# Cross-attention decoder layers with routed experts and gated MLPs

A Trainium2 kernel in raw Bass, and a series of changes to it. Each change is traced through the code, then its result is given.

`attention` runs over groups of sequences: with `full` true there are 16 groups of 2 slots and 14 units, otherwise 8 groups of 4 slots and 2 units. The sync engine loads turned context into `raw` and natural context into `cn`, and the gpsimd engine splits `raw` into a high and a low half in `cxt`. The tensor engine forms scores in `ps_s` from split queries and split context; the vector engine takes maxima, the scalar engine exponentials, and the probabilities are transposed, summed against `cn`, normalised and projected. `steps` skews these stages over four later units, and the first groups and the tail are written out so that `live` can drop calls, and `later` waits, for units that do not exist. Semaphores order everything, with one `ctx_in`, `ctxt_in`, `high_made` and `low_made` per slot.

## The inputs

The reference program's inputs, by name, type and shape:

~~~text
x: float32 [32, 56, 128]
ctx_768: float32 [32, 1500, 96]
mask_BxS2_bf1: bool [32, 1500]
L0_xattn_Wq: float32 [128, 128]
L0_xattn_bq: float32 [128]
L0_xattn_Wkv: float32 [256, 96]
L0_xattn_bkv: float32 [256]
L0_xattn_Wo: float32 [128, 128]
L0_xattn_bo: float32 [128]
L0_ffn_gate_w: float32 [9, 128]
L0_ffn_dyn_gate_w: float32 [8, 64, 128]
L0_ffn_dyn_up_w: float32 [8, 64, 128]
L0_ffn_dyn_down_w: float32 [8, 128, 64]
L0_ffn_sh_gate_w: float32 [1, 256, 128]
L0_ffn_sh_up_w: float32 [1, 256, 128]
L0_ffn_sh_down_w: float32 [1, 128, 256]
L1_xattn_Wq: float32 [128, 1024]
L1_xattn_Wk: float32 [96, 1024]
L1_xattn_Wv: float32 [96, 1024]
L1_xattn_Wo: float32 [1024, 128]
L1_xattn_bo: float32 [128]
L1_ffn_router_w: float32 [4, 128, 4]
L1_ffn_router_b: float32 [4, 4]
L1_ffn_ln_g: float32 [4, 4, 128]
L1_ffn_ln_b: float32 [4, 4, 128]
L1_ffn_w1: float32 [4, 4, 128, 512]
L1_ffn_b1: float32 [4, 4, 512]
L1_ffn_w2: float32 [4, 4, 512, 128]
L1_ffn_b2: float32 [4, 4, 128]
L2_xattn_Wq: float32 [128, 128]
L2_xattn_Wk: float32 [96, 128]
L2_xattn_Wv: float32 [96, 128]
L2_xattn_Wo: float32 [128, 128]
L2_ffn_Wg: float32 [8, 128]
L2_ffn_W1: float32 [8, 256, 128]
L2_ffn_W2: float32 [8, 256, 128]
L2_ffn_W3: float32 [8, 128, 256]
L3_xattn_Wq: float32 [128, 128]
L3_xattn_bq: float32 [128]
L3_xattn_Wk: float32 [96, 128]
L3_xattn_bk: float32 [128]
L3_xattn_Wv: float32 [96, 128]
L3_xattn_bv: float32 [128]
L3_ffn_weight: float32 [128, 128]
L3_ffn_bias: float32 [128]
~~~

## The kernel

This version passes the check below. Parts that the changes do not touch are left out, as marked.

~~~python
from contextlib import ExitStack
import concourse.bass as bass
from concourse import mybir
F32 = mybir.dt.float32
F32R = mybir.dt.float32r
U8 = mybir.dt.uint8
U32 = mybir.dt.uint32
ALU = mybir.AluOpType
ACT = mybir.ActivationFunctionType
AX = mybir.AxisListType
P = 128
D = 128
B, L = 32, 56
S, C = 1500, 96
T = B * L
NT = T // P
KT, NK = 12, 125
BANKS, BK = 3, 500
GT = KT // BANKS
CR = C + 2
CO = C + 1
PAIR = 2 * L
NP = B // 2
TC = 448
NC = T // TC
BIG = 1.5 * 2.0 ** 127
EPS = 1e-5
HEADS = 16
CAP = 280
ONLY = None
ROUND = 12582912.0
class Stage:
# ... lines 33 to 39 left out
    def sb(self, name, shape, dt=F32):
        return self.ctx.enter_context(self.nc.sbuf_tensor(f"{self.name}_{name}", shape, dt))
    def ps(self, name, shape):
        return self.ctx.enter_context(self.nc.psum_tensor(f"{self.name}_{name}", shape, F32))
    def sem(self, name):
        self.sems.append(self.nc.alloc_semaphore(f"{self.name}_{name}"))
        return self.sems[-1]
def chain(eng, sem):
    count = [0]
    def link(ins):
        count[0] += 1
        ins.then_inc(sem, 1)
        eng.wait_ge(sem, count[0])
    return link
def constants(nc, g):
    with ExitStack() as ctx:
# ... lines 56 to 59 left out
        def _(dve):
            link = chain(dve, dved)
            link(dve.memset(g.ones[:], 1.0))
            link(dve.memset(g.zeros[:], 0.0))
            link(dve.memset(g.xnt[:, T:T + 2 * PAIR], 0.0))
            link(dve.memset(g.half[:], -0.5))
        @block.gpsimd
        def _(pool):
            pool.memset(g.ident[:], 0.0).then_inc(cleared, 1)
            pool.memset(g.tri[:], 1.0).then_inc(cleared, 1)
            pool.memset(g.hm8[:], 1.0).then_inc(cleared, 1)
            pool.memset(g.hm64[:], 1.0).then_inc(cleared, 1)
            picks = ((g.pick_f0, 12, 64), (g.pick_f1, ME, 128), (g.pick_f2, 8, 256))
            for tile, _, _ in picks:
                pool.memset(tile[:], 1.0).then_inc(cleared, 1)
            pool.iota(g.iota8[:], [[1, 8]], base=0, channel_multiplier=0,
                      allow_small_or_imprecise_dtypes=True).then_inc(cleared, 1)
            pool.wait_ge(cleared, 8)
            pool.affine_select(out=g.ident[:], in_=g.ident[:], compare_op=ALU.not_equal, fill=1.0, base=0,
                               pattern=[[-1, P]], channel_multiplier=1).then_inc(cleared, 1)
            pool.affine_select(out=g.tri[:], in_=g.tri[:], compare_op=ALU.is_ge, fill=0.0, base=0,
                               pattern=[[1, P]], channel_multiplier=-1).then_inc(cleared, 1)
            def band(tile, cols, width, n):
                pool.affine_select(out=tile, in_=tile, compare_op=ALU.is_ge, fill=0.0, base=0,
                                   pattern=[[-width, cols]], channel_multiplier=1).then_inc(cleared, 1)
                pool.wait_ge(cleared, n + 1)
                pool.affine_select(out=tile, in_=tile, compare_op=ALU.is_ge, fill=0.0, base=width - 1,
                                   pattern=[[width, cols]], channel_multiplier=-1).then_inc(cleared, 1)
            band(g.hm8[:], 16, 8, 10)
            band(g.hm64[:], 2, 64, 12)
            for tile, cols, width in picks:
                v = tile[:].rearrange("e (c w) -> e c w", w=width)
                pool.affine_select(out=v, in_=v, compare_op=ALU.is_equal, fill=0.0, base=0,
                                   pattern=[[-1, cols], [0, width]], channel_multiplier=1).then_inc(cleared, 1)
            pool.wait_ge(cleared, 17)
            pool.tensor_copy(g.pick_f0[:, 9 * 64:12 * 64].rearrange("e (c w) -> e c w", w=64),
                             g.pick_f0[:, 8 * 64:9 * 64].rearrange("e (c w) -> e c w", c=1).broadcast_to([9, 3, 64])
                             ).then_inc(cleared, 1)
            pool.wait_ge(cleared, 18)
def context_prep(nc, g, ctx_d, mask_d, ctx_t):
    with ExitStack() as ctx:
# ... lines 101 to 112 left out
        def _(sp):
            sp.dma_start(mask8[:], mask_d).then_inc(mask_in, 16)
            for h in range(2):
                sp.dma_start(nat[:, h, :, :].rearrange("p t c -> p (t c)"), ctx_v[:, h, :]).then_inc(loaded[h], 16)
            sp.wait_ge(mask_done, 2)
            sp.dma_start(ctx_t[:, C + 1, :], maskf[:]).then_inc(mask_out, 16)
            with sp.Fori(1, NP) as i:
                for h in range(2):
                    sp.wait_ge(turned, 6 * i - 3 + 3 * h - 0)
                    sp.dma_start(nat[:, h, :, :].rearrange("p t c -> p (t c)"),
                                 ctx_v[:, bass.ds(2 * i + h, 1), :].rearrange("p o c -> p (o c)")
                                 ).then_inc(loaded[h], 16)
            sp.wait_ge(mask_out, 16)
        @block.tensor
        def _(pe):
            def pair(i, first):
                for h in range(2):
                    pe.wait_ge(loaded[h], 16 * (i + 1))
                    for k in range(BANKS):
                        if not first:
                            pe.wait_ge(kept, 6 * i + 3 * h + k - 5)
                        for q in range(GT):
                            m = pe.transpose(ps[3 * h + k][0:C, q * NK:(q + 1) * NK], nat[:, h, k * GT + q, :],
                                             g.ident[0:NK, 0:NK])
                        m.then_inc(turned, 1)
            pair(0, True)
            with pe.Fori(1, NP) as i:
                pair(i, False)
        @block.vector
        def _(dve):
# ... lines 143 to 148 left out
            dve.tensor_scalar(maskf[:], maskf[:], BIG, None, ALU.mult).then_inc(mask_done, 1)
            def pair(i, first):
                for h in range(2):
                    for k in range(BANKS):
# ... lines 153 to 160 left out
        def _(act):
            act.wait_ge(ones, 1)
            with act.Fori(0, NP) as i:
                for h in range(2):
                    act.wait_ge(kept, 6 * i + 3 * h + 3)
                    act.dma_start(ctx_t[bass.ds(2 * i + h, 1), 0:CO, :].rearrange("o r s -> (o r) s"), tr[:, h, :]
                                  ).then_inc(stored[h], 16)
            for h in range(2):
                act.wait_ge(stored[h], 16 * NP)
def renorm(nc, g, name, base, addt=None, scale=None, raw_t=None, norm=True):
    with ExitStack() as ctx:
# ... lines 172 to 203 left out
        def _(dve):
            link = chain(dve, dved)
            for n, a, b in groups:
# ... lines 207 to 209 left out
                if addt is not None:
                    dve.wait_ge(turned, n + 1)
                    dve.tensor_tensor(v, v, psa[n][:, 0:b - a, :], ALU.add).then_inc(based, 1)
                    dve.wait_ge(based, n + 1)
                if norm:
# ... lines 215 to 218 left out
                    link(dve.tensor_reduce(var[:, a:b], sq[:, a:b, :], AX.X, ALU.add))
                    dve.tensor_scalar(var[:, a:b], var[:, a:b], 1.0 / D, EPS, ALU.mult, ALU.add).then_inc(varred, 1)
            for n, a, b in groups if norm else ():
                dve.wait_ge(powed, n + 1)
                dve.tensor_tensor(g.xn[:, a:b, :], xc[:, a:b, :], bc(rstd, a, b), ALU.mult).then_inc(normed, 1)
        @block.gpsimd
        def _(pool):
            for n, a, b in groups if norm else ():
                pool.wait_ge(varred, n + 1)
                pool.tensor_tensor(rstd[:, a:b], var[:, a:b], g.half[:, a:b], ALU.pow).then_inc(powed, 1)
        @block.scalar
        def _(act):
            for n, a, b in groups if raw_t is not None else ():
                act.wait_ge(raw_turned, n + 1)
                act.activation(raw_t[:, a * P:b * P].rearrange("p (t c) -> p t c", c=P), psb[n][:, 0:b - a, :],
                               ACT.Copy).then_inc(raw_kept, 1)
            for n, a, b in groups if norm else ():
                act.wait_ge(back, n + 1)
                act.activation(g.xnt[:, a * P:b * P].rearrange("p (t c) -> p t c", c=P), psb[n][:, 0:b - a, :],
                               ACT.Copy).then_inc(kept, 1)
def attention(nc, g, name, ctx_d, ctx_t, heads, kc, scale, loads, turns, masked, q_bias, o_bias, mask_row, vo_direct):
    hc = heads // kc
    with ExitStack() as outer:
# ... lines 242 to 246 left out
        with ExitStack() as ctx:
# ... lines 248 to 276 left out
            def _(sp):
                sp.wait_ge(cleared, len(clears))
                for t, f, src in moves:
                    with nc.allow_non_contiguous_dma(reason="biases as columns"):
                        sp.dma_start(f(t), src).then_inc(loaded, 16)
                sp.wait_ge(loaded, 16 * len(moves))
            @block.tensor
            def _(pe):
                pe.wait_ge(loaded, 16 * len(moves))
                for n, (lhs, rhs, rows, cols, _, _) in enumerate(jobs):
                    if n >= 8:
                        pe.wait_ge(kept, n - 7)
                    if n == nturn:
                        pe.wait_ge(mixed, 1 if vo_direct else 2)
                    if rhs is None:
                        src = lhs()
                        k = src.shape[0]
                        m = pe.transpose(ps[n % 8][0:rows, 0:cols], src, g.ident[0:k, 0:k])
                    else:
                        m = pe.matmul(ps[n % 8][0:rows, 0:cols], lhs(), rhs(), start=True, stop=True)
                    m.then_inc(made, 1)
            @block.vector
            def _(dve):
# ... lines 300 to 304 left out
                for n, (_, _, rows, cols, dst, sc) in enumerate(jobs):
                    if n == nturn:
                        dve.wait_ge(kept, nturn) if nturn else None
                        dve.wait_ge(loaded, 16 * len(moves))
                        for q, (dst_w, src_w, w) in enumerate(((wkm, "wkT", CR), (wvm, "wvT", CO))):
                            if q == 1 and vo_direct:
                                continue
                            s4 = tile[src_w][:, :, :].rearrange("p k (o c) -> p k o c", o=1)
# ... lines 313 to 315 left out
                            else:
                                m4 = hm[:, 0:hc].rearrange("p (k h c) -> p k h c", k=1, c=1)
                                ins = dve.tensor_tensor(d4, s4.broadcast_to([P, kc, hc, w]),
                                                        m4.broadcast_to([P, kc, hc, w]), ALU.mult)
                            ins.then_inc(mixed, 1)
                    dve.wait_ge(made, n + 1)
# ... lines 322 to 324 left out
                    dve.tensor_scalar(out, src, sc, None, ALU.mult).then_inc(kept, 1)
        full = heads == HEADS
        gp = 1 if full else 2
        ng = NP // gp
        slots = 2 * gp
        nu = 2 * HEADS * L // P if full else gp
        total = nu * ng
        tg = gp * PAIR
        hq = min(heads, TC // PAIR)
        nq = heads // hq
        width = heads * L if full else P // 2
        with ExitStack() as ctx:
            st = Stage(nc, ctx, name + "m")
            raw = st.sb("raw", [CR, slots, S])
            cxt = st.sb("cxt", [CR, slots, 2, S], F32R)
            cn = st.sb("cn", [NK, slots, KT, CO])
            q32 = st.sb("q32", [CR, TC])
            qhi, qlo = (st.sb(n, [CR, slots, width if full else P], F32R) for n in ("qhi", "qlo"))
            prob = st.sb("prob", [P, 2, S])
            prob_t = st.sb("prob_t", [NK, 2, KT, P])
            bank_max, neg_max = st.sb("bank_max", [P, 2, BANKS]), st.sb("neg_max", [P, 2])
            den, on = st.sb("den", [P, 2]), st.sb("on", [P, 2, CO])
            on_t = st.sb("on_t", [CO, slots, width])
            ps_s = st.ps("ps_s", [P, BANKS, 512])
            ps_t = [st.ps(f"ps_t{n}", [P, 512]) for n in range(2)]
            ps_o, ps_r, ps_q = st.ps("ps_o", [P, 512]), st.ps("ps_r", [P, 512]), st.ps("ps_q", [P, 512])
            ctx_in = [st.sem(f"ctx_in{h}") for h in range(slots)]
            ctxt_in = [st.sem(f"ctxt_in{h}") for h in range(slots)]
            high_made = [st.sem(f"high_made{h}") for h in range(slots)]
            low_made = [st.sem(f"low_made{h}") for h in range(slots)]
            (ones_set, scored, bank_maxed, maxed, exped, turned, kept_dve, kept_act, summed, denned, normed,
             o_turned, o_kept, q_made, q_added, q_kept, projected, out_kept) = (st.sem(x) for x in (
                 "ones_set", "scored", "bank_maxed", "maxed", "exped", "turned", "kept_dve", "kept_act", "summed",
                 "denned", "normed", "o_turned", "o_kept", "q_made", "q_added", "q_kept", "projected", "out_kept"))
            ctx_v = ctx_d.rearrange("b (p t) c -> p b t c", t=KT)
            block = ctx.enter_context(nc.Block())
            def sequences(u):
                u %= nu
                return [u * slots // nu] if full else [2 * u, 2 * u + 1]
            def first_of(u):
                return not full or u % nu % (nu // 2) == 0
            def used(h):
                return (h + 1) * nu // 2 if full else h // 2 + 1
            peel = -(-4 // nu)
            behind = 1 + 3 // nu
            def steps(eng, step):
                for i in range(peel):
                    for u in range(nu):
                        step(i, u)
                with eng.Fori(peel, ng) as i:
                    for u in range(nu):
                        step(i, u)
                for u in range(4):
                    step(ng, u)
            def live(i, u, lag):
                return not isinstance(i, int) or 0 <= nu * i + u - lag < total
            def later(i, u, lag):
                return not isinstance(i, int) or nu * i + u - lag > 0
            @block.sync
            def _(sp):
                sp.wait_ge(ones_set, 3)
                def load(i, first):
                    for h in range(slots):
                        if not first:
                            sp.wait_ge(low_made[h], i)
                        sp.dma_start(raw[:, h, :], ctx_t[bass.ds(slots * i + h, 1), :, :].rearrange("o r s -> (o r) s")
                                     ).then_inc(ctxt_in[h], 16)
                    for h in range(slots):
                        if not first:
                            sp.wait_ge(summed, nu * i - nu + used(h))
                        sp.dma_start(cn[:, h, :, 0:C],
                                     ctx_v[:, bass.ds(slots * i + h, 1), :, :].rearrange("p o t c -> p (o t) c")
                                     ).then_inc(ctx_in[h], 16)
                load(0, True)
                with sp.Fori(1, ng) as i:
                    load(i, False)
                for h in range(slots):
                    sp.wait_ge(ctx_in[h], 16 * ng)
                    sp.wait_ge(ctxt_in[h], 16 * ng)
            @block.gpsimd
            def _(pool):
                def split(i, first):
                    for h in range(slots):
                        pool.wait_ge(ctxt_in[h], 16 * (i + 1))
                        if not first:
                            pool.wait_ge(scored, BANKS * (nu * i - nu + used(h)))
                        pool.tensor_copy(cxt[:, h, 0, :], raw[:, h, :]).then_inc(high_made[h], 1)
                        pool.wait_ge(high_made[h], i + 1)
                        pool.tensor_tensor(cxt[:, h, 1, :], raw[:, h, :], cxt[:, h, 0, :].bitcast(F32), ALU.subtract
                                           ).then_inc(low_made[h], 1)
                split(0, True)
                with pool.Fori(1, ng) as i:
                    split(i, False)
            @block.tensor
            def _(pe):
                def queries(i, q):
                    n = nq * i + q
                    if not isinstance(n, int) or n > 0:
                        pe.wait_ge(q_kept, n)
                    if q == 0 and (not isinstance(i, int) or i > behind):
                        pe.wait_ge(out_kept, i - behind)
                    for h in range(hq):
                        m = pe.matmul(ps_q[0:CR, h * tg:(h + 1) * tg], a_w[:, q * hq + h, :],
                                      g.xnt[:, bass.ds(i * tg, tg)], start=True, stop=True)
                    m.then_inc(q_made, 1)
                def scores(i, u):
                    v = nu * i + u
                    for h in sequences(u) if first_of(u) else ():
                        pe.wait_ge(low_made[h], i + 1)
                    if u == 0:
                        pe.wait_ge(q_kept, nq * (i + 1))
                    for k in range(BANKS):
                        if later(i, u, 0):
                            pe.wait_ge(exped, BANKS * (v - 1) + k + 1)
                        keys = slice(k * BK, (k + 1) * BK)
                        for h in sequences(u):
                            at = (slice(u * P - h * width, (u + 1) * P - h * width)) if full else slice(0, P)
                            for part, w in ((qhi, 0), (qhi, 1), (qlo, 0)):
                                m = pe.matmul(ps_s[:, k, 0:BK], part[:, h, at], cxt[:, h, w, keys],
                                              start=(part is qhi and w == 0 and h == sequences(u)[0]),
                                              stop=(part is qlo and h == sequences(u)[-1]))
                        m.then_inc(scored, 1)
                def turn(i, u, k):
                    v = nu * i + u
                    pe.wait_ge(exped, BANKS * v + k + 1)
                    if k < 2:
                        if later(i, u, 0):
                            pe.wait_ge(*((kept_dve, 2 * v) if k == 0 else (kept_act, v)))
                    else:
                        pe.wait_ge(kept_dve, 2 * v + 1)
                    for q in range(GT):
                        t = k * GT + q
                        m = pe.transpose(ps_t[(BANKS * u + k) % 2][0:NK, q * P:(q + 1) * P],
                                         prob[:, u % 2, t * NK:(t + 1) * NK], g.ident[:])
                    m.then_inc(turned, 1)
                def sums(i, u):
                    v = nu * i + u
                    pe.wait_ge(kept_dve, 2 * v + 2)
                    pe.wait_ge(kept_act, v + 1)
                    for h in sequences(u) if first_of(u) else ():
                        pe.wait_ge(ctx_in[h], 16 * (i + 1 + (u // nu)))
                    if later(i, u, 0):
                        pe.wait_ge(normed, v)
                    hs = sequences(u)
                    part = P // len(hs)
                    for n, h in enumerate(hs):
# ... lines 471 to 481 left out
                def project(i):
                    pe.wait_ge(o_kept, nu * (i + 1))
                    n = nq * (i + behind + 1)
                    pe.wait_ge(q_kept, min(n, nq * (ng + 1)) if isinstance(i, int) else n)
                    for h in range(heads):
                        m = pe.matmul(ps_q[:, 0:tg], vo[:, h, :], on_t[:, :, h * L:(h + 1) * L],
                                      start=(h == 0), stop=(h == heads - 1))
                    m.then_inc(projected, 1)
                def step(i, u):
                    if live(i, u, 0):
                        scores(i, u)
                    if live(i, u, 1):
                        turn(i, u - 1, 0)
                        turn(i, u - 1, 1)
                    if (u - 4) % nu == nu - 1 and live(i, u, 4):
                        project(i + (u - 4) // nu)
                    if live(i, u, 3):
                        o_turn(i, u - 3)
                    if live(i, u, 0) and u == nu - 1:
                        for q in range(nq):
                            queries(i + 1, q)
                    if live(i, u, 2):
                        sums(i, u - 2)
                    if live(i, u, 1):
                        turn(i, u - 1, 2)
                for q in range(nq):
                    queries(0, q)
                steps(pe, step)
            @block.vector
            def _(dve):
                def queries(i):
                    for q in range(nq):
                        n = nq * i + q
                        src = ps_q[0:CR, 0:hq * tg].rearrange("p (h b l) -> p b h l", h=hq, b=slots)
                        mid = q32[:, 0:hq * tg].rearrange("p (b h l) -> p b h l", b=slots, h=hq)
                        bias = cb[:, q * hq:(q + 1) * hq].rearrange("p (b h l) -> p b h l", b=1, l=1)
                        dve.wait_ge(q_made, n + 1)
                        dve.tensor_tensor(mid, src, bias.broadcast_to([CR, slots, hq, L]), ALU.add
                                          ).then_inc(q_added, 1)
                        if full:
                            cols = slice(q * hq * L, (q + 1) * hq * L)
                            views = [(qhi[:, :, cols], qlo[:, :, cols], q32[:, 0:hq * tg].rearrange(
# ... lines 524 to 532 left out
                        for m, (hi, lo, x) in enumerate(views):
                            ins = dve.tensor_tensor(lo, x, hi.bitcast(F32), ALU.subtract)
                        ins.then_inc(q_kept, 1)
                def maxima(i, u):
                    s = u % 2
                    v = nu * i + u
                    for k in range(BANKS):
                        dve.wait_ge(scored, BANKS * v + k + 1)
                        dve.tensor_reduce(bank_max[:, s, k:k + 1], ps_s[:, k, 0:BK], AX.X, ALU.max
                                          ).then_inc(bank_maxed, 1)
                    dve.wait_ge(bank_maxed, BANKS * (v + 1))
                    dve.tensor_reduce(neg_max[:, s:s + 1], bank_max[:, s, :], AX.X, ALU.max, negate=True
                                      ).then_inc(maxed, 1)
                def keep(i, u, k):
                    v = nu * i + u
                    dve.wait_ge(turned, BANKS * v + k + 1)
                    if later(i, u, 1):
                        dve.wait_ge(summed, v - 1)
                    dve.tensor_copy(prob_t[:, u % 2, k * GT:(k + 1) * GT, :],
                                    ps_t[(BANKS * u + k) % 2][0:NK, :].rearrange("p (t r) -> p t r", t=GT)
                                    ).then_inc(kept_dve, 1)
                def normalise(i, u):
                    s = u % 2
                    v = nu * i + u
                    dve.wait_ge(summed, v + 1)
                    dve.reciprocal(den[:, s:s + 1], ps_o[:, C:CO]).then_inc(denned, 1)
                    dve.wait_ge(denned, v + 1)
                    if later(i, u, 1):
                        dve.wait_ge(o_turned, v - 1)
                    dve.tensor_scalar(on[:, s, :], ps_o[:, 0:CO], den[:, s:s + 1], None, ALU.mult
                                      ).then_inc(normed, 1)
                def step(i, u):
                    if live(i, u, 0):
                        maxima(i, u)
                    if live(i, u, 1):
                        keep(i, u - 1, 0)
                        keep(i, u - 1, 1)
                    if live(i, u, 0) and u == nu - 1:
                        queries(i + 1)
                    if live(i, u, 2):
                        normalise(i, u - 2)
                dve.memset(qhi[:].bitcast(F32), 0.0).then_inc(ones_set, 1)
                dve.memset(qlo[:].bitcast(F32), 0.0).then_inc(ones_set, 1)
                dve.memset(cn[:, :, :, C:CO], 1.0).then_inc(ones_set, 1)
                dve.wait_ge(ones_set, 2)
                queries(0)
                steps(dve, step)
            @block.scalar
            def _(act):
                def exps(i, u):
                    s = u % 2
                    v = nu * i + u
                    act.wait_ge(maxed, v + 1)
                    if later(i, u, 1):
                        act.wait_ge(turned, BANKS * (v - 1))
                    for k in range(BANKS):
                        act.activation(prob[:, s, k * BK:(k + 1) * BK], ps_s[:, k, 0:BK], ACT.Exp,
                                       bias=neg_max[:, s:s + 1]).then_inc(exped, 1)
                def keep(i, u):
                    v = nu * i + u
                    act.wait_ge(turned, BANKS * (v + 1))
                    if later(i, u, 1):
                        act.wait_ge(summed, v - 1)
                    act.activation(prob_t[:, u % 2, 2 * GT:KT, :],
                                   ps_t[(BANKS * u + 2) % 2][0:NK, :].rearrange("p (t r) -> p t r", t=GT),
                                   ACT.Copy).then_inc(kept_act, 1)
                def o_keep(i, u):
                    v = nu * i + u
                    act.wait_ge(o_turned, v + 1)
                    if u % nu == 0 and (not isinstance(i, int) or v > 0):
                        act.wait_ge(projected, i + u // nu)
                    flat = on_t[:].rearrange("p b c -> p (b c)")
                    act.activation(flat[:, u % nu * P:(u % nu + 1) * P], ps_r[0:CO, 0:P], ACT.Copy
                                   ).then_inc(o_kept, 1)
                def out(i):
                    act.wait_ge(projected, i + 1)
                    act.activation(g.addt[:, bass.ds(i * tg, tg)], ps_q[:, 0:tg], ACT.Identity,
                                   bias=ob[:, 0:1]).then_inc(out_kept, 1)
                def step(i, u):
                    if live(i, u, 0):
                        exps(i, u)
                    if (u - 4) % nu == nu - 1 and live(i, u, 4):
                        out(i + (u - 4) // nu)
                    if live(i, u, 3):
                        o_keep(i, u - 3)
                    if live(i, u, 1):
                        keep(i, u - 1)
                steps(act, step)
def head_rows(x, part):
    if len(x.shape) == 2:
        return x.rearrange("(h k d) c -> k h d c", h=HEADS, k=2)[part]
    return x.rearrange("(h k d) -> k h d", h=HEADS, k=2)[part]
def col(x):
    return x.rearrange("(p o) -> p o", o=1)
def spread(x, n):
    return x.rearrange("p (t o) -> p t o", o=1).broadcast_to([P, NT, n])
def logits(nc, g, name, xt, experts, w_dram, b_dram, w_turned, out):
    with ExitStack() as ctx:
        st = Stage(nc, ctx, name)
        raw, w, bias = st.sb("raw", [16, D]), st.sb("w", [D, experts]), st.sb("bias", [1, experts])
        psw, psl = st.ps("psw", [P, 512]), st.ps("psl", [P, NT, experts])
        loaded, turned, kept, made, done = (st.sem(x) for x in ("loaded", "turned", "kept", "made", "done"))
        n_in = 1 + (b_dram is not None)
        block = ctx.enter_context(nc.Block())
        @block.sync
        def _(sp):
            if b_dram is not None:
                sp.dma_start(bias[:], b_dram.rearrange("(o e) -> o e", o=1)).then_inc(loaded, 16)
            sp.dma_start(w[:] if w_turned else raw[0:experts, :], w_dram).then_inc(loaded, 16)
            sp.wait_ge(loaded, 16 * n_in)
        @block.tensor
        def _(pe):
            pe.wait_ge(loaded, 16 * n_in)
            if not w_turned:
                pe.transpose(psw[:, 0:experts], raw[0:experts, :], g.ident[0:experts, 0:experts]).then_inc(turned, 1)
                pe.wait_ge(kept, 1)
            for t in range(NT):
                if b_dram is not None:
                    pe.matmul(psl[:, t, :], g.ones[0:1, :], bias[:], start=True, stop=False)
                m = pe.matmul(psl[:, t, :], xt[:, t * P:(t + 1) * P], w[:], start=b_dram is None, stop=True)
            m.then_inc(made, 1)
        @block.vector
        def _(dve):
            if not w_turned:
                dve.wait_ge(turned, 1)
                dve.tensor_copy(w[:], psw[:, 0:experts]).then_inc(kept, 1)
            dve.wait_ge(made, 1)
            dve.tensor_copy(out, psl[:, :, :]).then_inc(done, 1)
def turn_weights(nc, g, name, experts, src, dst):
    with ExitStack() as ctx:
# ... lines 663 to 667 left out
        def _(pe):
            for n in range(4):
                for t in range(4 * n, min(4 * n + 4, NT)):
                    m = pe.transpose(ps[n][0:experts, (t % 4) * P:(t % 4 + 1) * P], src[:, t, :], g.ident[:])
                m.then_inc(made, 1)
        @block.vector
        def _(dve):
            for n in range(4):
                a, b = 512 * n, min(512 * n + 512, T)
                dve.wait_ge(made, n + 1)
                dve.tensor_copy(dst[0:experts, a:b], ps[n][0:experts, 0:b - a]).then_inc(kept, 1)
def route_mixer(nc, g, full, gw):
    with ExitStack() as ctx:
        st = Stage(nc, ctx, "mixer")
# ... lines 682 to 776 left out
        def _(act):
            for n, tile in enumerate(exps):
                act.wait_ge(asked, n + 1)
                act.activation(tile, tile, ACT.Exp).then_inc(exped, 1)
        @block.tensor
        def _(pe):
            pe.wait_ge(masked, 1)
            m = mask[:].rearrange("p t e -> p (t e)")
            pe.matmul(ps[:, 0:NT * 8], g.tri[:], m, start=True, stop=True)
            pe.matmul(pst[:, 0:NT * 8], g.ones[:], m, start=True, stop=True).then_inc(counted, 1)
def route_top2(nc, g, name, lg, experts, of_probs, w, wsum):
    with ExitStack() as ctx:
# ... lines 789 to 796 left out
        def _(dve):
            link = chain(dve, dved)
            if of_probs:
                link(dve.memset(v[:], -1.0))
                link(dve.tensor_reduce(s1[:], lg, AX.X, ALU.max))
                dve.tensor_tensor(v[:, :, 0:experts], lg, spread(s1[:], experts), ALU.subtract).then_inc(asked, 1)
                dve.wait_ge(exped, 1)
                link(dve.tensor_reduce(s1[:], v[:, :, 0:experts], AX.X, ALU.add))
# ... lines 805 to 816 left out
            if not of_probs:
                dve.tensor_tensor(v[:, :, 0:2], top[:, :, 0:2], top[:, :, 0:1].broadcast_to([P, NT, 2]),
                                  ALU.subtract).then_inc(asked, 1)
                dve.wait_ge(exped, 1)
                link(dve.tensor_copy(top[:, :, 0:2], v[:, :, 0:2]))
# ... lines 822 to 831 left out
        def _(act):
            act.wait_ge(asked, 1)
            t = v[:, :, 0:experts if of_probs else 2]
            act.activation(t, t, ACT.Exp).then_inc(exped, 1)
def gated_mlp(nc, g, name, packs, up_srcs, down_srcs, pick, experts, gwt):
    with ExitStack() as outer:
        so = Stage(nc, outer, name)
        wg, wu, wd = (so.sb(n, [P, packs, D]) for n in ("wg", "wu", "wd"))
        with ExitStack() as ctx:
# ... lines 841 to 849 left out
            def _(sp):
                for w, k, n, src in up_srcs:
                    sp.dma_start(raw[w][:, k:k + n, :], src.rearrange("(k p) d -> p k d", p=P)).then_inc(loaded, 16)
                for k, n, src in down_srcs:
                    sp.dma_start(raw[2][:, k * P:(k + n) * P].rearrange("d (e i) -> d e i", e=src.shape[0]),
                                 src.rearrange("e d i -> d e i")).then_inc(loaded, 16)
                sp.wait_ge(loaded, 16 * n_in)
            @block.tensor
            def _(pe):
                pe.wait_ge(loaded, 16 * n_in)
                for n, (src, _) in enumerate(jobs):
                    if n >= 8:
                        pe.wait_ge(kept, n - 7)
                    pe.transpose(ps[n % 8][:, 0:P], src, g.ident[:]).then_inc(made, 1)
            @block.vector
            def _(dve):
                for n, (_, dst) in enumerate(jobs):
                    dve.wait_ge(made, n + 1)
                    dve.tensor_copy(dst, ps[n % 8][:, 0:P]).then_inc(kept, 1)
        with ExitStack() as ctx:
# ... lines 870 to 877 left out
            def _(pe):
                def down(c, k):
                    n = packs * c + k
                    pe.wait_ge(weighted, n + 1)
                    pe.matmul(ps_y[:, 0:TC], wd[:, k, :], hid[:, k % 2, :], start=(k == 0), stop=(k == packs - 1)
                              ).then_inc(added, 1)
                def chunk(c, first):
                    x = g.xnt[:, bass.ds(c * TC, TC)]
                    for k in range(packs):
# ... lines 887 to 904 left out
            def _(act):
                def chunk(c, first):
                    for k in range(packs):
                        n = packs * c + k
                        act.wait_ge(gated, n + 1)
                        if not first or k >= 2:
                            act.wait_ge(upped, n - 1)
                        act.activation(sg[:, k % 2, :], ps_g[k % 2][:, 0:TC], ACT.Silu).then_inc(silued, 1)
                    act.wait_ge(added, packs * (c + 1))
                    act.activation(g.addt[:, bass.ds(c * TC, TC)], ps_y[:, 0:TC], ACT.Copy).then_inc(kept, 1)
                chunk(0, True)
                with act.Fori(1, NC) as c:
                    chunk(c, False)
            @block.vector
            def _(dve):
                def chunk(c, first):
                    for k in range(packs):
                        n = packs * c + k
                        dve.wait_ge(silued, n + 1)
                        dve.wait_ge(made, n + 1)
                        dve.tensor_tensor(up[:, k % 2, :], sg[:, k % 2, :], ps_u[k % 2][:, 0:TC], ALU.mult
                                          ).then_inc(upped, 1)
                        dve.wait_ge(upped, n + 1)
                        if not first or k >= 2:
                            dve.wait_ge(added, n - 1)
                        dve.tensor_tensor(hid[:, k % 2, :], up[:, k % 2, :], ps_w[k % 2][:, 0:TC], ALU.mult
                                          ).then_inc(weighted, 1)
                chunk(0, True)
                with dve.Fori(1, NC) as c:
                    chunk(c, False)
ME, MF = 4, 4
def moe_layer(nc, g, name, w1_d, w2_d, b1_d, b2_d, lg_d, lb_d, gwt):
    with ExitStack() as ctx:
# ... lines 938 to 947 left out
        def _(sp):
            sp.dma_start(w1[:].rearrange("h e k f -> h e (k f)"), w1_d.rearrange("e h f -> h e f")).then_inc(loaded, 16)
            with nc.allow_non_contiguous_dma(reason="vectors as columns"):
                sp.dma_start(b1[:], b1_d.rearrange("e (k p) -> p e k", p=P)).then_inc(loaded, 16)
                for t, src in ((b2, b2_d), (lng, lg_d), (lnb, lb_d)):
                    sp.dma_start(t[:], src.rearrange("e h -> h e")).then_inc(loaded, 16)
            sp.dma_start(w2[:].rearrange("p e k h -> p (e k) h"), w2_d.rearrange("e (k p) h -> p (e k) h", p=P)
                         ).then_inc(loaded, 16)
            sp.wait_ge(loaded, 96)
        @block.tensor
        def _(pe):
            pe.wait_ge(loaded, 96)
            def chunk(c, first):
                def down(e, k):
                    n = 16 * c + 4 * e + k
# ... lines 963 to 988 left out
        def _(act):
            act.wait_ge(loaded, 96)
            def chunk(c, first):
                for e in range(ME):
                    for k in range(MF):
                        n = 16 * c + 4 * e + k
                        act.wait_ge(upped, n + 1)
                        if not (first and e == 0 and k < 2):
                            act.wait_ge(summed, n - 1)
                        act.activation(hid[:, k % 2, :], ps_h[k % 2][:, 0:TC], ACT.Gelu, bias=b1[:, e, k:k + 1]
                                       ).then_inc(gelued, 1)
            chunk(0, True)
            with act.Fori(1, NC) as c:
                chunk(c, False)
        @block.vector
        def _(dve):
            dve.wait_ge(loaded, 96)
            def scale(c, e, first):
                m = 4 * c + e
                if not (first and e < 2):
                    dve.wait_ge(upped, 4 * (m - 1))
                dve.tensor_scalar(xe[:, e % 2, :], g.xnt[:, bass.ds(c * TC, TC)], lng[:, e:e + 1], lnb[:, e:e + 1],
                                  ALU.mult, ALU.add).then_inc(scaled, 1)
            def chunk(c, first):
                scale(c, 0, first)
                for e in range(ME):
# ... lines 1015 to 1025 left out
                    else:
                        dve.scalar_tensor_tensor(y[:], ps_y[e % 2][:, 0:TC], b2[:, e:e + 1], wb[:, e % 2, :],
                                                 ALU.add, ALU.mult).then_inc(yed, 1)
                        dve.wait_ge(yed, m + 1)
                        dve.tensor_tensor(out, out, y[:], ALU.add).then_inc(added, 1)
            chunk(0, True)
            with dve.Fori(1, NC) as c:
# ... lines 1033 to 1045 left out
        def _(sp):
            sp.dma_start(w[:, 0, :], w_d).then_inc(loaded, 16)
            with nc.allow_non_contiguous_dma(reason="bias as a column"):
                sp.dma_start(b[:], col(b_d)).then_inc(loaded, 16)
            sp.wait_ge(loaded, 32)
# ... lines 1051 to 1088 left out
        def _(pe):
            pe.wait_ge(quantised, 1)
            for n in range(4):
                for q in range(4 * n, min(4 * n + 4, NT)):
                    m = pe.transpose(ps[n][:, (q % 4) * P:(q % 4 + 1) * P], g.xn[:, q, :], g.ident[:])
                m.then_inc(turned, 1)
            pe.wait_ge(quantised, 2)
            pe.transpose(ps[4][:, 0:P], w[:, 0, :], g.ident[:]).then_inc(turned, 1)
            pe.wait_ge(kept, 5)
            for c in range(NC):
                pe.matmul(ps[c][:, 0:TC], wt[:], xt[:, c * TC:(c + 1) * TC], start=True, stop=True).then_inc(made, 1)
        @block.scalar
        def _(act):
            act.wait_ge(loaded, 32)
            for c in range(NC):
                act.wait_ge(made, c + 1)
                act.activation(g.addt[:, c * TC:(c + 1) * TC], ps[c][:, 0:TC], ACT.Identity, bias=b[:, 0:1]
                               ).then_inc(done, 1)
class Globals:
    pass
def build(nc, a, out):
    with ExitStack() as ctx:
# ... lines 1111 to 1119 left out
        ctx_t = nc.dram_tensor("ctx_t", [B, CR, S], F32, kind="Internal").ap()
# ... lines 1121 to 1126 left out
                def _(sp):
                    sp.dma_start(g.x[:], a["x"].rearrange("b l d -> (b l) d").rearrange("(t p) d -> p t d", p=P)
                                 ).then_inc(loaded, 16)
                    sp.wait_ge(loaded, 16)
# ... lines 1131 to 1194 left out
                    def _(dve):
                        dve.tensor_copy(hid[:], g.xn[:]).then_inc(copied, 1)
# ... lines 1197 to 1260 left out
                def _(sp):
                    sp.dma_start(out.rearrange("b l d -> (b l) d").rearrange("(t p) d -> p t d", p=P), g.x[:]
                                 ).then_inc(stored, 16)
                    sp.wait_ge(stored, 16)
_INS = ["x", "ctx_768", "mask_BxS2_bf1", "L0_xattn_Wq", "L0_xattn_bq", "L0_xattn_Wkv", "L0_xattn_bkv", "L0_xattn_Wo",
# ... lines 1266 to 1271 left out
def kernel(**inputs):
# ... lines 1273 to 1278 left out
    for name in _INS:
# ... lines 1280 to 1283 left out
        args[name] = nc.dram_tensor(f"in_{name}", a.shape, _mybir.dt.from_np(a.dtype), kind="ExternalInput").ap()
    out = nc.dram_tensor("out_0", (B, L, D), F32, kind="ExternalOutput").ap()
# ... lines 1286 to 1289 left out
~~~

## The check

Each version is built for the chip and then run in the instruction-level simulator with its race detector on. The run must end, and the outputs must be finite and agree with the reference within bounds. A version can fail by a data race (a PSUM bank conflict among them), a semaphore race, a deadlock, NaN or inf, wrong values, a read of memory that it has not written, or a refusal by the build. The simulator fills memory that was never written with NaN and refuses most reads of bytes that still belong to an earlier tile.

## Change 1, to the kernel above

This one passes the check and is taken as given; some later changes start from it.

~~~diff
--- before.py
+++ after.py
@@ -380,6 +380,10 @@
                 return not isinstance(i, int) or 0 <= nu * i + u - lag < total
             def later(i, u, lag):
                 return not isinstance(i, int) or nu * i + u - lag > 0
+            def low_part(eng, i, h):
+                eng.wait_ge(high_made[h], i + 1)
+                eng.tensor_tensor(cxt[:, h, 1, :], raw[:, h, :], cxt[:, h, 0, :].bitcast(F32), ALU.subtract
+                                  ).then_inc(low_made[h], 1)
             @block.sync
             def _(sp):
                 sp.wait_ge(ones_set, 3)
~~~

## Change 2, on top of change 1

~~~diff
--- before.py
+++ after.py
@@ -580,6 +580,9 @@
                 dve.memset(cn[:, :, :, C:CO], 1.0).then_inc(ones_set, 1)
                 dve.wait_ge(ones_set, 2)
                 queries(0)
+                if not full:
+                    for u in range(nu):
+                        low_part(dve, 0, 2 * u)
                 steps(dve, step)
             @block.scalar
             def _(act):
~~~

When `full` is false, the change makes the vector engine run `low_part` for group 0 on the even slots before `steps`. Two things are to be checked: whether the writes of `cxt[:, h, 1, :]` by the vector engine and by `split` are ordered, and whether each count of `low_made[h]` that `load` and `scores` await still proves the work it stands for.

With `full` false there are 4 slots and `nu` is 2, so the new calls cover slots 0 and 2. `low_part(dve, 0, 0)` waits for `high_made[0]` at 1 and writes `cxt[:, 0, 1, :]`. In `split(0, True)` the gpsimd engine also waits for `high_made[0]` at 1 and then issues its own `pool.tensor_tensor(cxt[:, h, 1, :], ...`. The single increment from `pool.tensor_copy` releases both. Neither writer waits for the other's `low_made[0]`, and the two engines share no program order. Two writes of the same 98 x 1500 elements are therefore unordered, which is a data race in slot 0 of group 0.

`low_made[0]` and `low_made[2]` now gain 2 in group 0. `load` for group 1 waits for 1, which the quicker writer supplies while the other may still be reading `raw[:, 0, :]`. `scores` for group 1 waits for 2, which group 0 alone provides before group 1 is split. Both of these faults need group 1, so the double write comes first.

Verdict: it fails with a data race.

Result: the version failed with a data race.

~~~text
RaceCondition: Single-core race (core 0)
WRITE(a3m_cxt) without proper synchronization with prior op WRITE(a3m_cxt) which is DVE instruction #7491, but this WRITE is only synchronized with DVE instructions through #7485.
Prior Instruction I-17514 : DVE TensorTensor wait:S[a3m_high_made0]>=1 out=[dt.float32r@a3m_cxt_set+1500:[[12000, 98], [1, 1500]]] in=[dt.float32@a3m_raw_set:[[6000, 98], [1, 1500]], dt.float32@a3m_cxt_set:[[12000, 98], [1, 1500]]] op=AluOpType.subtract  update:S[a3m_low_made0]++1
Current Instruction I-16935 :  PL TensorTensor wait:S[a3m_high_made0]>=1 out=[dt.float32r@a3m_cxt_set+1500:[[12000, 98], [1, 1500]]] in=[dt.float32@a3m_raw_set:[[6000, 98], [1, 1500]], dt.float32@a3m_cxt_set:[[12000, 98], [1, 1500]]] op=AluOpType.subtract  update:S[a3m_low_made0]++1
~~~

## Change 3, on top of change 1

~~~diff
--- before.py
+++ after.py
@@ -371,9 +371,12 @@
                 for i in range(peel):
                     for u in range(nu):
                         step(i, u)
-                with eng.Fori(peel, ng) as i:
+                with eng.Fori(peel, ng if full else ng - 1) as i:
                     for u in range(nu):
                         step(i, u)
+                if not full:
+                    for u in range(nu):
+                        step(ng - 1, u)
                 for u in range(4):
                     step(ng, u)
             def live(i, u, lag):
@@ -387,21 +390,26 @@
             @block.sync
             def _(sp):
                 sp.wait_ge(ones_set, 3)
-                def load(i, first):
+                def load_turned(i, first):
                     for h in range(slots):
                         if not first:
                             sp.wait_ge(low_made[h], i)
                         sp.dma_start(raw[:, h, :], ctx_t[bass.ds(slots * i + h, 1), :, :].rearrange("o r s -> (o r) s")
                                      ).then_inc(ctxt_in[h], 16)
+                def load(i, first):
                     for h in range(slots):
                         if not first:
                             sp.wait_ge(summed, nu * i - nu + used(h))
                         sp.dma_start(cn[:, h, :, 0:C],
                                      ctx_v[:, bass.ds(slots * i + h, 1), :, :].rearrange("p o t c -> p (o t) c")
                                      ).then_inc(ctx_in[h], 16)
+                load_turned(0, True)
+                load_turned(1, False)
                 load(0, True)
-                with sp.Fori(1, ng) as i:
+                with sp.Fori(1, ng - 1) as i:
+                    load_turned(i + 1, False)
                     load(i, False)
+                load(ng - 1, False)
                 for h in range(slots):
                     sp.wait_ge(ctx_in[h], 16 * ng)
                     sp.wait_ge(ctxt_in[h], 16 * ng)
@@ -409,13 +417,13 @@
             def _(pool):
                 def split(i, first):
                     for h in range(slots):
-                        pool.wait_ge(ctxt_in[h], 16 * (i + 1))
-                        if not first:
-                            pool.wait_ge(scored, BANKS * (nu * i - nu + used(h)))
-                        pool.tensor_copy(cxt[:, h, 0, :], raw[:, h, :]).then_inc(high_made[h], 1)
-                        pool.wait_ge(high_made[h], i + 1)
-                        pool.tensor_tensor(cxt[:, h, 1, :], raw[:, h, :], cxt[:, h, 0, :].bitcast(F32), ALU.subtract
-                                           ).then_inc(low_made[h], 1)
+                        if full:
+                            pool.wait_ge(ctxt_in[h], 16 * (i + 1))
+                            if not first:
+                                pool.wait_ge(scored, BANKS * (nu * i - nu + used(h)))
+                            pool.tensor_copy(cxt[:, h, 0, :], raw[:, h, :]).then_inc(high_made[h], 1)
+                        if full or h % 2:
+                            low_part(pool, i, h)
                 split(0, True)
                 with pool.Fori(1, ng) as i:
                     split(i, False)
@@ -573,6 +581,8 @@
                         keep(i, u - 1, 1)
                     if live(i, u, 0) and u == nu - 1:
                         queries(i + 1)
+                    if not full and live(i, u, -nu):
+                        low_part(dve, i + 1, 2 * u)
                     if live(i, u, 2):
                         normalise(i, u - 2)
                 dve.memset(qhi[:].bitcast(F32), 0.0).then_inc(ones_set, 1)
@@ -580,9 +590,16 @@
                 dve.memset(cn[:, :, :, C:CO], 1.0).then_inc(ones_set, 1)
                 dve.wait_ge(ones_set, 2)
                 queries(0)
+                if not full:
+                    for u in range(nu):
+                        low_part(dve, 0, 2 * u)
                 steps(dve, step)
             @block.scalar
             def _(act):
+                def high_part(i, u):
+                    for h in sequences(u):
+                        act.wait_ge(ctxt_in[h], 16 * (i + 1))
+                        act.activation(cxt[:, h, 0, :], raw[:, h, :], ACT.Copy).then_inc(high_made[h], 1)
                 def exps(i, u):
                     s = u % 2
                     v = nu * i + u
@@ -621,6 +638,11 @@
                         o_keep(i, u - 3)
                     if live(i, u, 1):
                         keep(i, u - 1)
+                    if not full and live(i, u, -nu):
+                        high_part(i + 1, u)
+                if not full:
+                    for u in range(nu):
+                        high_part(0, u)
                 steps(act, step)
 def head_rows(x, part):
     if len(x.shape) == 2:
~~~

When `full` is false, the change moves the split of `raw` to three engines, and for all layers it loads `raw` one group ahead. Two things are to be checked: whether `high_part` and `low_part` overwrite `cxt` only after `scores` has read the previous group, and whether the waits among `load_turned`, `load`, `high_part`, `low_part` and `sums` form no cycle.

With `full` false, slots 2u and 2u + 1 are read by `scores(i, u)` alone. `high_part(i + 1, u)` follows `exps(i, u)`, which waits for `maxed` at v + 1; that is raised after `scored` reached 3v + 3, the third bank's last matmul. Matmuls end in program order (the Trainium skill, "TensorE: Matmul & The Clock Gate"), so the reads are over. `low_part` waits for `high_made[h]` at i + 2 and inherits this. Even slots belong to the vector engine and odd ones to gpsimd, one increment each. The loop ends at i = 6 and integer 7 makes `live` false, so group 7 is the last.

Raw loads run 0, 1, then 2 to `ng - 1`. `load_turned(i + 1)` needs `low_made[h]` at i + 1, and stands behind `load(i - 1)`, which needs sums of group i - 2. With `full` false, that is work of earlier steps, and `sums` in step i needs only `load(i - 1)`. With `full` true, `split(i)` needs scores of group i - 1, whose sums need at most `load(i - 1)`. In a step, `low_part` on the vector engine also waits behind the scalar engine's `keep(i, u - 1)`, whose `turn` stands behind `sums(i, u - 2)`; that needs `normed` from the `normalise` of the step before. No wait points forward.

Verdict: it passes the check.

Result: the version passed the check.

## Change 4, to the kernel above

~~~diff
--- before.py
+++ after.py
@@ -371,9 +371,12 @@
                 for i in range(peel):
                     for u in range(nu):
                         step(i, u)
-                with eng.Fori(peel, ng) as i:
+                with eng.Fori(peel, ng if full else ng - 1) as i:
                     for u in range(nu):
                         step(i, u)
+                if not full:
+                    for u in range(nu):
+                        step(ng - 1, u)
                 for u in range(4):
                     step(ng, u)
             def live(i, u, lag):
~~~

The change ends the loop in `steps` one group earlier when `full` is false and writes that last group out as `step(ng - 1, u)`. Two things are to be checked: whether every engine that calls `steps` still runs each group once and in order, and whether `live`, `later` and `project` give an integer `ng - 1` the waits that the loop gave it.

`steps` is called by the tensor, vector and scalar engines, each with its own `step`. With `full` false, `ng` is 8, `nu` 2 and `peel` 2: groups 0 and 1 are written out, `eng.Fori` covers 2 to 6, and `step(ng - 1, u)` adds group 7 before the four calls at `ng`. With `full` true the bound remains 16. The sync and gpsimd loops still reach `ng`, so loads and splits match all 8 groups.

For integer 7, `live` tests 14 + u - lag. With u of 0 or 1 and lags 0 to 4 this lies between 10 and 15, below `total` = 16, so every call stays live as it was for the loop's index. `later` compares the same kind of positive number with 0 and keeps its waits. `project(5)` waits for `min(nq * 8, nq * 9)`, which is the `nq * 8` of the loop. `queries(8, 0)` passes `i > behind` and waits for `out_kept` at 6; its columns 1792 to 2015 of `g.xnt` are the 224 that `constants` cleared.

Verdict: it passes the check.

Result: the version passed the check.
